# A change to a kernel

A Trainium2 kernel in Tile for eight cores. Each change is traced through the code before it is run; then its result is given, and at the end why.

## The inputs

From the reference program:

~~~python
kernel_name = 'mk_prb_d1_jaxref_r2_31404b'
~~~

The reference program's inputs, by name, type and shape, before any split over the cores:

~~~text
L0_attn_x: bfloat16 [4, 1024, 1024]
L0_attn_Wq: bfloat16 [1024, 1024]
L0_attn_Wv: bfloat16 [1024, 1024]
L0_attn_Wg: bfloat16 [1024, 1024]
L0_attn_Wo: bfloat16 [1024, 1024]
L0_attn_beta: bfloat16 [16]
L0_attn_ln_g: bfloat16 [1024]
L0_attn_ln_b: bfloat16 [1024]
L0_ffn_router_w: bfloat16 [64, 1024]
L0_ffn_w1: bfloat16 [64, 384, 1024]
L0_ffn_v1: bfloat16 [64, 384, 1024]
L0_ffn_w2: bfloat16 [64, 384, 1024]
~~~

## The kernel

This version passes the check below.

~~~python
from concourse import mybir
import concourse.bass as bass
from concourse.libnrt import PhysicalAddress, get_dma_mask_from_physical, logical_to_physical_core_id
BF = mybir.dt.bfloat16
F32 = mybir.dt.float32
I32 = mybir.dt.int32
U32 = mybir.dt.uint32
ALU = mybir.AluOpType
ACT = mybir.ActivationFunctionType
AX = mybir.AxisListType
GROUP = [list(range(8))]
D = 1024
NT = 512
NE = 64
EL = 8
F = 384
KB = 1024
SA = 192
SB = 320
CUT = 2 * SA
EARLY = 4 * CUT
def input_shard_spec():
    e = (("core_a", "core_b", "hbm"), None, None)
    return {"L0_ffn_w1": e, "L0_ffn_v1": e, "L0_ffn_w2": e}
def send_to_rank0(tc, cc, sends):
    for arm in tc.SwitchCoreId([mybir.EngineType.Pool]):
        r = arm.logical % 8
        phys = [logical_to_physical_core_id(arm.logical - r + q, arm.node_id_4, trn_type="TRN2") for q in range(8)]
        masks = [get_dma_mask_from_physical(p, phys[0]) for p in phys]
        if r:
            pa = PhysicalAddress.from_phys(phys[0], node_id=arm.node_id_4)
            for sem, (_, parts) in zip(cc.sems, sends):
                for land, src in parts:
                    cc.remote_dma(land[:, r, :], src, remote_sem=sem, pid=pa.pnc, routing_id=pa.rid,
                                  dma_engine_mask=masks[r])
        else:
            cc.wait_entry_barrier(synchronizes=[land for land, _ in sends])
            total = sum(bin(m).count("1") for m in masks[1:])
            for sem, (land, parts) in zip(cc.sems, sends):
                cc.wait_inc(sem, total * len(parts), acquire=[land])
def kernel(tc, ins, outs):
    import contextlib
    nc = tc.nc
    out2d = outs[0].rearrange("b s d -> (b s) d")
    x2d = ins["L0_attn_x"].rearrange("b s d -> (b s) d")
    rw, w1, v1, w2 = (ins["L0_ffn_" + n] for n in ("router_w", "w1", "v1", "w2"))
    ET = mybir.EngineType
    dense = nc.dram_tensor("dense", [EARLY + 128, D], BF)
    sync_dep = mybir.DependencyInfo(mybir.DependencyClass.Sync, mybir.DependencyReason.DATA)
    def after(later, earlier):
        tc.add_manual_dep(later.ins, earlier.ins.name, sync_dep)
    loads = []
    def ld(dst, src, depth=2, transpose=False):
        i = (nc.sync.dma_start_transpose if transpose else nc.sync.dma_start)(dst, src)
        if depth and len(loads) >= depth:
            after(i, loads[-depth])
        loads.append(i)
        return i
    with contextlib.ExitStack() as st:
        big = st.enter_context(tc.sbuf_pool(name="big", bufs=1))
        cst = st.enter_context(tc.sbuf_pool(name="cst", bufs=1))
        tmp = st.enter_context(tc.sbuf_pool(name="tmp", bufs=2))
        psA = st.enter_context(tc.psum_pool(name="psA", bufs=4))
        psH = st.enter_context(tc.psum_pool(name="psH", bufs=2))
        st.enter_context(tc.manual_schedule(engines={ET.PE, ET.SP, ET.Pool, ET.DVE, ET.Activation}))
        def at(kb, shape, dt, name):
            return big.tile(shape, dt, name=name, offset=int(kb * KB))
        def ct(shape, dt, name):
            return cst.tile(shape, dt, name=name)
        def psa():
            return psA.tile([128, 512], F32, name="ps", tag="a")
        pid = nc.sync.partition_id()
        rowa = nc.sync.snap((pid // 2) * 1024 + (pid % 2) * SA)
        rowb = nc.sync.snap((pid // 2) * 1024 + CUT + (pid % 2) * SB)
        xtok = [at(104 + 2 * k, [128, D], BF, f"xtok{k}") for k in range(4)]
        ld(xtok[0][:], x2d[bass.ds(rowa, 128), :], depth=0)
        ld(xtok[1][0:64, :], x2d[bass.ds(rowa + 128, 64), :], depth=0)
        ld(xtok[1][64:128, :], x2d[bass.ds(rowb, 64), :], depth=0)
        ld(xtok[2][:], x2d[bass.ds(rowb + 64, 128), :], depth=0)
        ld(xtok[3][:], x2d[bass.ds(rowb + 192, 128), :], depth=0)
        rws = at(44, [64, D], BF, "rws")
        ld(rws[:], rw[:, :], depth=0)
        def load_w(n, kb, depth):
            t = at(kb, [128, 8, D], BF, "w" + n)
            i = [ld(t[:, 4 * hf:4 * hf + 4, :],
                    ins["L0_attn_W" + n][hf * 512:(hf + 1) * 512, :].rearrange("(c p) n -> p c n", p=128), depth)
                 for hf in range(2)]
            return t, i
        beta = ct([128, 8], BF, "beta")
        b2 = ins["L0_attn_beta"].rearrange("(c two) -> two c", two=2)
        for hh in range(2):
            ld(beta[hh * 64:(hh + 1) * 64, :], b2[hh:hh + 1, :].to_broadcast([64, 8]), depth=0)
        Wv, _ = load_w("v", 72, 0)
        Wg, _ = load_w("g", 88, 3)
        lngb = ct([128, 2, 8], BF, "lngb")
        for i, n in enumerate(("ln_g", "ln_b")):
            ld(lngb[:, i, :], ins["L0_attn_" + n].rearrange("(c p) -> p c", p=128), depth=3)
        zt = at(46, [128, 1024], BF, "zt")
        nc.vector.memset(zt[:], 0.0)
        ones = ct([128, 128], BF, "ones")
        nc.vector.memset(ones[:], 1.0)
        nhalf = ct([128, 1], F32, "nhalf")
        nc.vector.memset(nhalf[:], -0.5)
        mskb = ct([128, 2, NE], BF, "mskb")
        nc.vector.memset(mskb[:], 0.0)
        zflat = dense[:, :].rearrange("r d -> (r d)")
        zsize = [262144] * 6 + [131072]
        zoff = [sum(zsize[:i]) for i in range(len(zsize))]
        def zero(z, eng):
            n = zsize[z]
            return eng(zflat[zoff[z]:zoff[z] + n].rearrange("(p a f) -> p a f", p=128, f=1024),
                       zt[:].unsqueeze(1).to_broadcast([128, n // 131072, 1024]))
        warm = ct([128, 1], F32, "warm")
        nc.scalar.activation(warm[:], nhalf[:], ACT.Exp)
        pidg = nc.gpsimd.partition_id()
        ident = ct([128, 128], BF, "ident")
        nc.gpsimd.affine_select(out=ident[:], in_=ones[:], pattern=[[1, 128]], compare_op=ALU.is_equal, fill=0.0,
                                base=0, channel_multiplier=-1)
        tri = ct([128, 128], BF, "tri")
        nc.gpsimd.affine_select(out=tri[:], in_=ones[:], pattern=[[1, 128]], compare_op=ALU.is_gt, fill=0.0,
                                base=0, channel_multiplier=-1)
        iq = ct([128, 256], F32, "iq")
        nc.gpsimd.iota(iq[:], pattern=[[1, 256]], base=0, channel_multiplier=0, allow_small_or_imprecise_dtypes=True)
        ip = ct([128, 1], F32, "ip")
        nc.gpsimd.iota(ip[:], pattern=[[0, 1]], base=0, channel_multiplier=1, allow_small_or_imprecise_dtypes=True)
        RH = ct([128, EL, 68], BF, "RH")
        nc.gpsimd.tensor_copy(RH[:, :, 65], ip[:].to_broadcast([128, EL]))
        nc.gpsimd.memset(RH[:, :, 66:67], 1.0)
        rst = at(172, [128, EL, 32], F32, "rst")
        nc.gpsimd.memset(rst[:], 1.0)
        nc.gpsimd.memset(rst[:, :, 0:1], 0.0)
        ipi = ct([128, 1], I32, "ipi")
        nc.vector.tensor_copy(ipi[:], ip[:])
        plo = ct([128, 1], I32, "plo")
        nc.vector.tensor_single_scalar(plo[:], ipi[:], 7, op=ALU.bitwise_and)
        plf = ct([128, 1], F32, "plf")
        nc.vector.tensor_copy(plf[:], plo[:])
        jm = ct([128, 8], F32, "jm")
        nc.vector.tensor_scalar(jm[:], iq[:, :8], plf[:], None, op0=ALU.is_equal)
        phi = ct([128, 1], F32, "phi")
        nc.vector.tensor_tensor(phi[:], ip[:], plf[:], op=ALU.subtract)
        nc.vector.tensor_scalar(phi[:], phi[:], 0.125, 120.0, op0=ALU.mult, op1=ALU.add)
        selw = ct([128, 256], BF, "selw")
        nc.vector.tensor_scalar(selw[:], iq[:], phi[:], None, op0=ALU.is_equal)
        top = ct([128, 1], F32, "top")
        nc.vector.tensor_single_scalar(top[:], ip[:], 64.0, op=ALU.is_ge)
        sel1 = []
        for h in range(2):
            a, b = SA // 8 * h + 16, CUT // 8 + SB // 8 * h - 8
            nc.vector.tensor_single_scalar(phi[:], phi[:], float(a - (120 if h == 0 else SA // 8 * (h - 1) + 16)), op=ALU.add)
            ph_ = ct([128, 1], F32, f"ph{h}")
            nc.vector.scalar_tensor_tensor(ph_[:], top[:], float(b - a), phi[:], op0=ALU.mult, op1=ALU.add)
            sel1.append(ct([128, 128], BF, f"sel1{h}"))
            nc.vector.tensor_scalar(sel1[h][:], iq[:, :128], ph_[:], None, op0=ALU.is_equal)
        nc.vector.tensor_single_scalar(RH[:, :, 67], ip[:].to_broadcast([128, EL]), float(CUT // 8), op=ALU.is_ge)
        mv = ct([128, 4, 2], F32, "mv")
        rstd = ct([128, 4], F32, "rstd")
        xn = at(112, [128, 4, D], BF, "xn")
        xT = at(36, [128, 8, NT], BF, "xT")
        xnT = at(128, [128, 8, NT], BF, "xnT")
        rwT = ct([128, 8, NE], BF, "rwT")
        def transpose8(dst, src, copy, pool=None, tag="a"):
            pt = (pool or psA).tile([128, 8, 128], BF, name="pt" + tag, tag=tag)
            for c in range(8):
                nc.tensor.transpose(pt[:, c, :], src[:, c * 128:(c + 1) * 128], ident[:])
            copy(dst, pt[:])
        def raw_t(k):
            transpose8(xT[:, :, k * 128:(k + 1) * 128], xtok[k], nc.scalar.copy, psH, "hv"[k % 2])
        def norm_t(k, copy):
            transpose8(xnT[:, :, k * 128:(k + 1) * 128], xn[:, k, :], copy)
        def stats(k):
            stt = tmp.tile([128, 2, 6], F32, name="stt")
            for hf in range(2):
                nc.vector.bn_stats(stt[:, hf, :], xtok[k][:, hf * 512:(hf + 1) * 512])
            nc.vector.bn_aggr(mv[:, k, :], stt[:].rearrange("p a b -> p (a b)"))
            ve = tmp.tile([128, 1], F32, name="ve")
            nc.vector.tensor_scalar_add(ve[:], mv[:, k, 1:2], 1e-5)
            nc.gpsimd.tensor_tensor(rstd[:, k:k + 1], ve[:], nhalf[:, 0:1], op=ALU.pow)
        def normalise(k):
            nc.vector.tensor_scalar(xn[:, k, :], xtok[k][:], mv[:, k, 0:1], rstd[:, k:k + 1],
                                    op0=ALU.subtract, op1=ALU.mult)
        lam = ct([128, 8], F32, "lam")
        raw_t(0)
        stats(0)
        raw_t(1)
        stats(1)
        normalise(0)
        norm_t(0, nc.scalar.copy)
        raw_t(2)
        stats(2)
        normalise(1)
        norm_t(1, nc.scalar.copy)
        nc.scalar.activation(lam[:], beta[:], ACT.Exp, scale=-1.0)
        raw_t(3)
        stats(3)
        normalise(2)
        norm_t(2, nc.scalar.copy)
        normalise(3)
        norm_t(3, nc.vector.tensor_copy)
        pt = psA.tile([128, 8, 128], BF, name="pt", tag="a")
        for c in range(8):
            nc.tensor.transpose(pt[:, c, :NE], rws[:, c * 128:(c + 1) * 128], ident[:64, :64])
        nc.scalar.copy(rwT[:], pt[:, :, :NE])
        nc.vector.tensor_scalar_add(lam[:], lam[:], 1.0)
        nc.vector.reciprocal(lam[:], lam[:])
        lp32 = at(0, [128, 8, 256], F32, "lp32")
        nc.gpsimd.tensor_copy(lp32[:, :, 0], lam[:])
        w = 1
        while w < 256:
            nc.gpsimd.tensor_tensor(lp32[:, :, w:2 * w], lp32[:, :, 0:w],
                                    lp32[:, :, w - 1:w].to_broadcast([128, 8, w]), op=ALU.mult)
            w *= 2
        lampow = at(136, [128, 8, SB], BF, "lampow")
        lend = ct([128, 2, 8], F32, "lend")
        nc.gpsimd.tensor_copy(lend[:, 0, :], lp32[:, :, SA - 1])
        nc.gpsimd.tensor_tensor(lend[:, 1, :], lp32[:, :, 255], lp32[:, :, 63], op=ALU.mult)
        nc.gpsimd.tensor_tensor(lampow[:, :, 256:SB], lp32[:, :, 0:64],
                                lp32[:, :, 255:256].to_broadcast([128, 8, 64]), op=ALU.mult)
        y = at(141, [128, 8, NT], BF, "y")
        segs = ((0, SA), (SA, NT))
        vps = {}
        def v_mm(c, d0, d1):
            if c not in vps:
                vps[c] = psa()
            for d in range(d0, d1):
                nc.tensor.matmul(vps[c][:], lhsT=Wv[:, d, c * 128:(c + 1) * 128], rhs=xnT[:, d, :],
                                 start=d == 0, stop=d == 7)
        def scan(c):
            for a, z in segs:
                nc.vector.tensor_tensor_scan(y[:, c, a:z], lam[:, c:c + 1].to_broadcast([128, z - a]),
                                             vps[c][:, a:z], 0.0, op0=ALU.mult, op1=ALU.add)
        psr = psH.tile([128, 4, NE], F32, name="psr", tag="h")
        pss_ = psH.tile([128, 512], F32, name="pss_", tag="v")
        for c in range(2):
            v_mm(c, 0, 4)
        for c in range(8):
            nc.tensor.matmul(pss_[:, :NE], lhsT=ones[:], rhs=rwT[:, c, :], start=c == 0, stop=c == 7)
        srw = ct([128, NE], F32, "srw")
        nc.vector.tensor_copy(srw[:], pss_[:, :NE])
        for k in range(4):
            for c in range(8):
                nc.tensor.matmul(psr[:, k, :], lhsT=xT[:, c, k * 128:(k + 1) * 128], rhs=rwT[:, c, :],
                                 start=c == 0, stop=c == 7)
        for c in range(2):
            v_mm(c, 4, 8)
        for c in range(2, 4):
            v_mm(c, 0, 8)
        nm = ct([128, 4], F32, "nm")
        nc.vector.tensor_single_scalar(nm[:], mv[:, :, 0], -1.0, op=ALU.mult)
        lg = at(8, [128, 4, NE], F32, "lg")
        m8 = ct([128, 4, 8], F32, "m8")
        rep = at(9, [128, 4, NE], F32, "rep")
        msk = at(10, [128, 4, NE], F32, "msk")
        ex = at(11, [128, 4, NE], F32, "ex")
        bi = ct([128, 4], F32, "bi")
        sm = ct([128, 4], F32, "sm")
        for k in range(4):
            nc.vector.scalar_tensor_tensor(lg[:, k, :], srw[:], nm[:, k:k + 1], psr[:, k, :], op0=ALU.mult, op1=ALU.add)
        for k in range(4):
            nc.vector.max(m8[:, k, :], lg[:, k, :])
        nc.vector.scalar_tensor_tensor(bi[:], m8[:, :, 0], -1.0, rstd[:], op0=ALU.mult, op1=ALU.mult)
        for k in range(4):
            nc.scalar.activation(ex[:, k, :], lg[:, k, :], ACT.Exp, bias=bi[:, k:k + 1], scale=rstd[:, k:k + 1])
        for k in range(4):
            nc.vector.match_replace(rep[:, k, :], m8[:, k, :], lg[:, k, :], -3.0e38)
        nc.vector.tensor_tensor(msk[:], rep[:], lg[:], op=ALU.not_equal)
        nc.vector.tensor_tensor(ex[:], ex[:], msk[:], op=ALU.mult)
        nc.vector.tensor_reduce(sm[:], ex[:], axis=AX.X, op=ALU.add)
        nc.vector.reciprocal(sm[:], sm[:])
        for k in range(4):
            nc.vector.tensor_scalar(ex[:, k, :], ex[:, k, :], sm[:, k:k + 1], 1e-30, op0=ALU.mult, op1=ALU.max)
        Gs = ct([128, 8, 4, EL], BF, "Gs")
        nc.vector.tensor_tensor(Gs[:].rearrange("p s k e -> p k s e"), ex[:].rearrange("p k (s e) -> p k s e", s=8),
                                msk[:].rearrange("p k (s e) -> p k s e", s=8), op=ALU.mult)
        Gr = ct([128, 8, 4 * EL], BF, "Gr")
        with tc.collective(replica_groups=GROUP, shared_outs=[Gr[:]], sems=1) as cc:
            n = cc.remote_dma_broadcast_einops(Gr[:], Gs[:].rearrange("p s k e -> p s (k e)"), remote_sem=cc.sems[0],
                                               rearrange="R p S f -> S p R f")
            sent = cc.last_trigger
            cc.wait_inc(cc.sems[0], n, acquire=[Gr[:]])
        nc.scalar.copy(mskb[:, 0, :], msk[:, 0, :])
        nc.scalar.copy(mskb[0:64, 1, :], msk[0:64, 1, :])
        Wq, wq_i = load_w("q", 54, 2)
        after(wq_i[0], sent)
        ew = {}
        def load_e(e, transposes=True, rest=True):
            o = (e % 4) * 18
            if rest:
                ew[e, 2] = at(o + 12, [128, 3, D], BF, f"w2s{e}")
                ld(ew[e, 2][:], w2[e].rearrange("(a p) d -> p a d", p=128))
            if transposes:
                for i, (kb, src) in enumerate(((o, w1), (o + 6, v1))):
                    ew[e, i] = at(kb, [128, 8, F], BF, f"w{i}T{e}")
                    ld(ew[e, i][:], src[e], transpose=True)
        for z in range(7):
            zero(z, ld)
        load_e(0, transposes=False)
        load_e(1, transposes=False)
        gate = at(149, [128, 8, NT], BF, "gate")
        def gates(c):
            ps = psa()
            for d in range(8):
                nc.tensor.matmul(ps[:], lhsT=Wg[:, d, c * 128:(c + 1) * 128], rhs=xnT[:, d, :],
                                 start=d == 0, stop=d == 7)
            nc.scalar.activation(gate[:, c, :], ps[:], ACT.Silu)
        for c in range(8):
            scan(c)
            if c < 4:
                v_mm(c + 4, 0, 8)
        rg = at(48, [128, 8, 8, 32], BF, "rg")
        Grv = Gr[:].rearrange("p (b h) (k e) -> p k h b e", h=2, k=4)
        for j in range(8):
            o = [rg[:, h * 4:h * 4 + 4, j, :].rearrange("p k (b e) -> p k b e", b=4) for h in range(2)]
            for h in range(2):
                nc.scalar.activation(o[h], Grv[:, :, h, :, :], ACT.Copy, scale=jm[:, j:j + 1])
        nc.scalar.copy(lampow[:, :, 0:256], lp32[:])
        psG = psH.tile([128, 512], F32, name="psG", tag="h")
        for i, (h, k) in enumerate((h, k) for h in range(2) for k in range(4)):
            o = 120 - (SA // 8 * h if k == 0 else CUT // 8 + SB // 8 * h + 16 * k - 24)
            nc.tensor.matmul(psG[:, :256], lhsT=sel1[h][:] if k == 1 else selw[:, o:o + 128],
                             rhs=rg[:, h * 4 + k, :, :].rearrange("p j f -> p (j f)"), start=i == 0, stop=i == 7)
        ends = ct([128, 80], F32, "ends")
        nc.vector.tensor_copy(ends[:, 0:8], y[:, :, SA - 1])
        nc.vector.tensor_copy(ends[:, 8:16], y[:, :, NT - 1])
        ps = psa()
        for k in range(2):
            nc.tensor.matmul(ps[:, :NE], lhsT=ones[:], rhs=mskb[:, k, :], start=k == 0, stop=k == 1)
        nc.vector.tensor_copy(ends[:, 16:80], ps[:, :NE])
        eall = ct([128, 8, 80], F32, "eall")
        with tc.collective(replica_groups=GROUP, shared_outs=[eall[:]], sems=1) as cc:
            n = cc.remote_dma_broadcast_einops(eall[:], ends[:], remote_sem=cc.sems[0], repeat="R p f -> S p R f")
            cc.wait_inc(cc.sems[0], n, acquire=[eall[:]])
        Gt = at(52, [128, 32, EL], F32, "Gt")
        nc.vector.tensor_copy(Gt[:].rearrange("p j e -> p (j e)"), psG[:, :256])
        Ge = Gt[:].rearrange("p j e -> p e j")
        mk = at(53, [128, EL, 32], F32, "mk")
        nc.vector.tensor_single_scalar(mk[:], Ge, 0.0, op=ALU.is_gt)
        nc.scalar.copy(RH[:, :, 32:64], Ge)
        rel = at(171, [128, EL, 32], F32, "rel")
        nc.vector.tensor_tensor_scan(rel[:].rearrange("p e j -> p (e j)"), rst[:].rearrange("p e j -> p (e j)"),
                                     mk[:].rearrange("p e j -> p (e j)"), 0.0, op0=ALU.mult, op1=ALU.add)
        tot = ct([128, EL], BF, "tot")
        nc.vector.tensor_copy(tot[:], rel[:, :, 31])
        nc.scalar.copy(RH[:, :, 0:32], rel[:])
        ps = psa()
        nc.tensor.matmul(ps[:, :EL], lhsT=tri[:], rhs=tot[:], start=True, stop=True)
        gates(0)
        cpr = ct([128, EL], F32, "cpr")
        nc.vector.tensor_copy(cpr[:], ps[:, :EL])
        cin = ct([128, EL], F32, "cin")
        nc.vector.tensor_tensor(cin[:], cpr[:], tot[:], op=ALU.add)
        nc.vector.tensor_single_scalar(RH[:, :, 64], cpr[:], 200.0, op=ALU.min)
        ohb = at(8, [128, EL, 128], BF, "ohb")
        def onehot(e):
            oh = tmp.tile([128, 128], F32, name="oh")
            nc.vector.tensor_scalar(oh[:], iq[:, :128], cpr[:, e:e + 1], None, op0=ALU.is_ge)
            nc.vector.scalar_tensor_tensor(ohb[:, e, :], iq[:, :128], cin[:, e:e + 1], oh[:], op0=ALU.is_lt,
                                           op1=ALU.mult)
        slots = ct([128, EL, 68], F32, "slots")
        gates(1)
        for e in range(EL):
            onehot(e)
        gates(2)
        for hf in range(2):
            ps = psa()
            for e4 in range(4):
                e = hf * 4 + e4
                nc.tensor.matmul(ps[:, e4 * 68:(e4 + 1) * 68], lhsT=ohb[:, e, :], rhs=RH[:, e, :], start=True, stop=True)
            nc.vector.tensor_copy(slots[:, hf * 4:hf * 4 + 4, :].rearrange("p e f -> p (e f)"), ps[:, :272])
        qr = ct([128, EL], F32, "qr")
        nc.vector.tensor_tensor(qr[:], ip[:].to_broadcast([128, EL]), slots[:, :, 64], op=ALU.subtract)
        le = at(169, [128, EL, 32], F32, "le")
        nc.vector.tensor_tensor(le[:], slots[:, :, 0:32], qr[:].unsqueeze(2).to_broadcast([128, EL, 32]), op=ALU.is_le)
        cnt = ct([128, EL], F32, "cnt")
        nc.vector.tensor_reduce(cnt[:], le[:], axis=AX.X, op=ALU.add)
        ci = ct([128, EL], I32, "ci")
        nc.vector.tensor_copy(ci[:], cnt[:])
        cb = ct([128, EL], I32, "cb")
        nc.vector.tensor_single_scalar(cb[:], ci[:], 3, op=ALU.bitwise_and)
        bfl = ct([128, EL], F32, "bfl")
        nc.vector.tensor_copy(bfl[:], cb[:])
        xr = ct([128, EL], F32, "xr")
        nc.vector.tensor_tensor(xr[:], cnt[:], bfl[:], op=ALU.subtract)
        nc.vector.tensor_single_scalar(xr[:], xr[:], 0.25, op=ALU.mult)
        nc.vector.scalar_tensor_tensor(xr[:], slots[:, :, 65], 8.0, xr[:], op0=ALU.mult, op1=ALU.add)
        nc.vector.scalar_tensor_tensor(xr[:], bfl[:], 1024.0, xr[:], op0=ALU.mult, op1=ALU.add)
        xi = ct([128, EL], U32, "xi")
        nc.vector.tensor_copy(xi[:], xr[:])
        xgr, xgT = {}, {}
        def gather(e):
            xgr[e] = at(112 + 2 * e, [128, D], BF, f"xg{e}")
            nc.gpsimd.indirect_dma_start(out=xgr[e][:], out_offset=None, in_=x2d,
                                         in_offset=bass.IndirectOffsetOnAxis(ap=xi[:, e:e + 1], axis=0))
        rs_ = {}
        def token_stats(e):
            xg = xgr[e]
            st6 = tmp.tile([128, 2, 6], F32, name="st6")
            for hf in range(2):
                nc.vector.bn_stats(st6[:, hf, :], xg[:, hf * 512:(hf + 1) * 512])
            mv2 = tmp.tile([128, 2], F32, name="mv2")
            nc.vector.bn_aggr(mv2[:], st6[:].rearrange("p a b -> p (a b)"))
            ve = tmp.tile([128, 1], F32, name="ve")
            nc.vector.tensor_scalar_add(ve[:], mv2[:, 1:2], 1e-5)
            rs = tmp.tile([128, 1], F32, name="rs")
            nc.gpsimd.tensor_tensor(rs[:], ve[:], nhalf[:, 0:1], op=ALU.pow)
            rs_[e] = (mv2, rs)
        def token_norm(e):
            xg, (mv2, rs) = xgr[e], rs_[e]
            nb = tmp.tile([128, 1], F32, name="nb")
            nc.vector.scalar_tensor_tensor(nb[:], mv2[:, 0:1], -1.0, rs[:], op0=ALU.mult, op1=ALU.mult)
            nc.scalar.activation(xg[:], xg[:], ACT.Identity, bias=nb[:], scale=rs[:])
        def token_t(e):
            xgT[e] = at(157 + 2 * e, [128, 8, 128], BF, f"xgT{e}")
            transpose8(xgT[e][:], xgr[e], nc.scalar.copy)
        bsel = ct([128, 2, 16], F32, "bsel")
        par = nc.gpsimd.snap((pidg // 2) * 2)
        nc.gpsimd.tensor_copy(bsel[:], eall[:, bass.ds(par, 2), 0:16])
        hf_ = ct([128, 1], F32, "hf_")
        nc.gpsimd.tensor_copy(hf_[:], iq[:, bass.ds(pidg % 2, 1)])
        for e in range(EL):
            gather(e)
        S = [bsel[:, 0, 0:8]]
        for g, (cc_, o) in enumerate(((1, 0), (0, 8))):
            t = ct([128, 8], F32, f"S{g}")
            nc.vector.tensor_tensor(t[:], lend[:, g, :], S[-1], op=ALU.mult)
            nc.vector.tensor_tensor(t[:], t[:], bsel[:, cc_, o:o + 8], op=ALU.add)
            S.append(t[:])
        cry = ct([128, 2, 8], F32, "cry")
        nc.vector.tensor_scalar(cry[:, 0, :], S[0], hf_[:], None, op0=ALU.mult)
        dS = ct([128, 8], F32, "dS")
        nc.vector.tensor_tensor(dS[:], S[2], S[1], op=ALU.subtract)
        nc.vector.scalar_tensor_tensor(cry[:, 1, :], dS[:], hf_[:], S[1], op0=ALU.mult, op1=ALU.add)
        def carry(c):
            for g, (a, z) in enumerate(segs):
                nc.vector.scalar_tensor_tensor(y[:, c, a:z], lampow[:, c, 0:z - a], cry[:, g, c:c + 1], y[:, c, a:z],
                                               op0=ALU.mult, op1=ALU.add)
        for c in range(3, 8):
            gates(c)
        for c in range(8):
            carry(c)
        ye, hT = {}, {}
        def hidden(e):
            ph = psH.tile([128, 512], F32, name="ph", tag="h")
            pv = psH.tile([128, 512], F32, name="pv", tag="v")
            for i, pt in enumerate((ph, pv)):
                for a in range(3):
                    for d in range(8):
                        nc.tensor.matmul(pt[:, a * 128:(a + 1) * 128], lhsT=ew[e, i][:, d, a * 128:(a + 1) * 128],
                                         rhs=xgT[e][:, d, :], start=d == 0, stop=d == 7)
            sl = tmp.tile([128, F], BF, name="sl")
            nc.scalar.activation(sl[:], ph[:, :F], ACT.Silu)
            hT[e] = tmp.tile([128, F], BF, name="hT")
            nc.vector.tensor_tensor(hT[e][:], pv[:, :F], sl[:], op=ALU.mult)
        load_e(0, rest=False)
        load_e(1, rest=False)
        load_e(2)
        Wo, _ = load_w("o", 72, 2)
        pss = psH.tile([128, 512], F32, name="pss", tag="h")
        psq = psH.tile([128, 512], F32, name="psq", tag="v")
        y2s = {}
        acc = [at(173 + 2 * i, [128, NT], F32, f"acc{i}") for i in range(2)]
        accb = [at(177 + i, [128, NT], BF, f"accb{i}") for i in range(2)]
        def sums(c):
            for i, (t, p) in enumerate(((y[:, c, :], pss), (y2s[c][:], psq))):
                if c in (1, 2, 3, 4, 5):
                    nc.gpsimd.tensor_tensor(acc[i][:], (y[:, 0, :], y2s[0][:])[i] if c == 1 else acc[i][:], t, op=ALU.add)
                if c == 5:
                    nc.gpsimd.tensor_copy(accb[i][:], acc[i][:])
                if c > 5:
                    nc.tensor.matmul(p[:], lhsT=ones[:], rhs=t, start=c == 6, stop=False)
                if c == 7:
                    nc.tensor.matmul(p[:], lhsT=ones[:], rhs=accb[i][:], start=False, stop=True)
        for c in range(8):
            ps = psa()
            for d in range(8):
                nc.tensor.matmul(ps[:], lhsT=Wq[:, d, c * 128:(c + 1) * 128], rhs=xnT[:, d, :],
                                 start=d == 0, stop=d == 7)
            nc.vector.tensor_tensor(y[:, c, :], ps[:], y[:, c, :], op=ALU.mult)
            y2s[c] = tmp.tile([128, NT], BF, name="y2", tag="t3", bufs=3)
            nc.scalar.activation(y2s[c][:], y[:, c, :], ACT.Square)
            token_stats(c)
            if c >= 1:
                token_norm(c - 1)
                sums(c - 1)
            if c >= 2:
                token_t(c - 2)
            if c == 3:
                le2 = at(170, [128, EL, 32], F32, "le2")
                qr1 = ct([128, EL], F32, "qr1")
                nc.vector.tensor_scalar_add(qr1[:], qr[:], 1.0)
                nc.vector.tensor_tensor(le2[:], slots[:, :, 0:32], qr1[:].unsqueeze(2).to_broadcast([128, EL, 32]),
                                        op=ALU.is_equal)
                nc.vector.tensor_tensor(le2[:], le2[:], slots[:, :, 32:64], op=ALU.mult)
                wsl = ct([128, EL], F32, "wsl")
                nc.vector.tensor_reduce(wsl[:], le2[:], axis=AX.X, op=ALU.add)
                nc.vector.tensor_tensor(wsl[:], wsl[:], slots[:, :, 66], op=ALU.mult)
                late = ct([128, EL], F32, "late")
                nc.vector.tensor_tensor(late[:], slots[:, :, 66], slots[:, :, 67], op=ALU.mult)
                early = ct([128, EL], F32, "early")
                nc.vector.tensor_tensor(early[:], slots[:, :, 66], late[:], op=ALU.subtract)
                def dest(valid, width, base, spare, name):
                    sp = ct([128, 1], F32, name + "s")
                    nc.vector.tensor_scalar_add(sp[:], ip[:], float(spare))
                    dr = ct([128, EL], F32, name + "f")
                    nc.vector.scalar_tensor_tensor(dr[:], bfl[:], float(width - 1024), xr[:], op0=ALU.mult, op1=ALU.add)
                    nc.vector.tensor_scalar(dr[:], dr[:], sp[:], float(base), op0=ALU.subtract, op1=ALU.subtract)
                    nc.vector.tensor_tensor(dr[:], dr[:], valid[:], op=ALU.mult)
                    nc.vector.tensor_scalar(dr[:], dr[:], sp[:], None, op0=ALU.add)
                    di = ct([128, EL], U32, name)
                    nc.vector.tensor_copy(di[:], dr[:])
                    return di
                di = dest(early, CUT, 0, EARLY, "di")
        token_norm(7)
        token_t(6)
        sums(7)
        token_t(7)
        lng = ct([128, 2, 8], F32, "lng")
        nc.vector.tensor_copy(lng[:], lngb[:])
        mean = at(120, [128, NT], F32, "mean")
        nc.vector.tensor_single_scalar(mean[:], pss[:], 1.0 / D, op=ALU.mult)
        meanb = at(126, [128, NT], BF, "meanb")
        nc.scalar.copy(meanb[:], mean[:])
        m2 = at(124, [128, NT], F32, "m2")
        nc.vector.tensor_tensor(m2[:], mean[:], mean[:], op=ALU.mult)
        R = at(122, [128, NT], F32, "R")
        nc.vector.scalar_tensor_tensor(R[:], psq[:], 1.0 / D, m2[:], op0=ALU.mult, op1=ALU.subtract)
        nc.vector.tensor_scalar(R[:], R[:], 0.0, 1e-5, op0=ALU.max, op1=ALU.add)
        nc.scalar.activation(R[:], R[:], ACT.Sqrt)
        hidden(0)
        nc.vector.reciprocal(R[:], R[:])
        def apply_ln(c0):
            t3 = {}
            for c in (c0, c0 + 1):
                t1 = at(124 + c % 2, [128, NT], BF, f"t1{c}")
                nc.vector.tensor_tensor(t1[:], y[:, c, :], meanb[:], op=ALU.subtract)
                nc.vector.tensor_tensor(t1[:], t1[:], R[:], op=ALU.mult)
                t3[c] = tmp.tile([128, NT], BF, name="t3", tag="t3", bufs=3)
                nc.scalar.activation(t3[c][:], t1[:], ACT.Identity, bias=lng[:, 1, c:c + 1], scale=lng[:, 0, c:c + 1])
            for c in (c0, c0 + 1):
                nc.vector.tensor_tensor(y[:, c, :], t3[c][:], gate[:, c, :], op=ALU.mult)
        def output(e):
            ye[e] = at(157 + 2 * e, [128, D], BF, f"ye{e}")
            for n in range(2):
                ps = psa()
                for a in range(3):
                    nc.tensor.matmul(ps[:], lhsT=hT[e][:, a * 128:(a + 1) * 128],
                                     rhs=ew[e, 2][:, a, n * 512:(n + 1) * 512], start=a == 0, stop=a == 2)
                nc.scalar.activation(ye[e][:, n * 512:(n + 1) * 512], ps[:], ACT.Copy, scale=wsl[:, e:e + 1])
            nc.gpsimd.indirect_dma_start(out=dense[:, :],
                                         out_offset=bass.IndirectOffsetOnAxis(ap=di[:, e:e + 1], axis=0),
                                         in_=ye[e][:], in_offset=None, compute_op=ALU.add)
        ot = at(112, [128, 4, D], BF, "ot")
        def project(k, n, stop=True):
            ps = psa()
            for d in range(8):
                nc.tensor.matmul(ps[:], lhsT=y[:, d, k * 128:(k + 1) * 128], rhs=Wo[:, d, n * 512:(n + 1) * 512],
                                 start=d == 0, stop=stop and d == 7)
            return ps
        def add_to(k, n, ps, other, rows=128):
            nc.vector.tensor_tensor(ot[:rows, k, n * 512:(n + 1) * 512], ps[:rows, :],
                                    other[:rows, n * 512:(n + 1) * 512], op=ALU.add)
        def load_t(e):
            o = (e % 4) * 18
            for i, (kb, src) in enumerate(((o, w1), (o + 6, v1))):
                ew[e, i] = at(kb, [128, 8, F], BF, f"w{i}T{e}")
                ld(ew[e, i][:], src[e], transpose=True)
        def load_2(e):
            ew[e, 2] = at((e % 4) * 18 + 12, [128, 3, D], BF, f"w2s{e}")
            ld(ew[e, 2][:], w2[e].rearrange("(a p) d -> p a d", p=128))
        def project_to(k):
            for n in range(2):
                add_to(k, n, project(k, n), xtok[k])
        load_t(3)
        load_2(3)
        for e in range(1, EL):
            hidden(e)
            if e < 7:
                output(e - 1)
            if e + 3 < EL:
                load_t(e + 3)
                if e + 3 == 5:
                    load_2(5)
                elif e + 3 == 4:
                    load_2(4)
                elif e + 3 == 7:
                    load_2(6)
                    load_2(7)
            if e <= 2:
                apply_ln(4 * e - 4)
                apply_ln(4 * e - 2)
            if e in (3, 4):
                project_to(e - 1)
        la2 = at(88, [128, 8, D], BF, "la2")
        la3 = at(120, [128, 8, D], BF, "la3")
        la1 = at(149, [128, 8, 512], BF, "la1")
        issued0 = ct([128, 2], BF, "issued0")
        for i in range(2):
            nc.gpsimd.tensor_copy(issued0[:, i:i + 1], ew[7, i][:, 0, 0:1])
        with tc.collective(replica_groups=GROUP, shared_outs=[la2[:], la3[:]], sems=2, stream="to0",
                           alternate_barrier_sems=True) as cc:
            send_to_rank0(tc, cc, [(la2[:], [(la2, ot[:, 2, :])]), (la3[:], [(la3, ot[:, 3, :])])])
        output(6)
        output(7)
        mo0 = at(0, [128, 8, D], BF, "mo0")
        mo1 = at(18, [64, 8, D], BF, "mo1")
        with tc.collective(replica_groups=GROUP, shared_outs=[mo0[:], mo1[:]], sems=2) as cc:
            dv = dense[0:EARLY, :].rearrange("(s r) d -> s r d", s=8)
            for i, (m, a, z) in enumerate(((mo0, 0, 128), (mo1, 128, 192))):
                n = cc.remote_dma_broadcast_einops(m[:], dv[:, a:z, :], remote_sem=cc.sems[i],
                                                   rearrange="R S p d -> S p R d")
                cc.wait_inc(cc.sems[i], n, acquire=[m[:]])
        project_to(1)
        with tc.collective(replica_groups=GROUP, shared_outs=[la1[:]], sems=1, stream="to0",
                           alternate_barrier_sems=True) as cc:
            send_to_rank0(tc, cc, [
                (la1[:], [(la1[64 * n:64 * n + 64], ot[64:128, 1, 512 * n:512 * n + 512]) for n in range(2)])])
        def write_out(row, rows, src):
            return nc.sync.dma_start(out2d[row:row + rows, :], src, cond=(pid == 0))
        def write_half(row, p0, la):
            w_ = [write_out(row(0), 64, ot[p0:p0 + 64, 1, :])]
            for h in range(2):
                b0 = 1 - h
                r = row(2 * b0 + h)
                for n in range(2):
                    dst = out2d.rearrange("(b s) (n f) -> n s b f", b=4, n=2)[n, r - 1024 * b0:r - 1024 * b0 + 64, b0:, :]
                    w_.append(nc.sync.dma_start(dst, la[64 * n:64 * n + 64, 2 * b0 + h::2, :], cond=(pid == 0)))
            return w_
        ra = lambda c: (c // 2) * 1024 + (c % 2) * SA
        rb = lambda c: (c // 2) * 1024 + CUT + (c % 2) * SB
        ws = []
        for k, la in ((2, la2), (3, la3)):
            ws += [write_out(rb(c) + 64 + 128 * (k - 2), 128, la[:, c, :] if c else ot[:, k, :]) for c in range(8)]
        ws += write_half(rb, 64, la1)
        p0s = [project(0, n, stop=False) for n in range(2)]
        for n in range(2):
            for r in range(8):
                nc.tensor.matmul(p0s[n][:], lhsT=ident[:], rhs=mo0[:, r, n * 512:(n + 1) * 512], start=False, stop=r == 7)
            add_to(0, n, p0s[n], xtok[0])
        for n in range(2):
            ps = psa()
            for r in range(8):
                nc.tensor.matmul(ps[0:64, :], lhsT=ident[0:64, 0:64], rhs=mo1[:, r, n * 512:(n + 1) * 512],
                                 start=r == 0, stop=r == 7)
            add_to(1, n, ps, ot[:, 1, :], rows=64)
        lb0 = at(36, [128, 8, D], BF, "lb0")
        lb1 = at(52, [128, 8, 512], BF, "lb1")
        with tc.collective(replica_groups=GROUP, shared_outs=[lb0[:], lb1[:]], sems=2, stream="to0",
                           alternate_barrier_sems=True) as cc:
            send_to_rank0(tc, cc, [
                (lb0[:], [(lb0, ot[:, 0, :])]),
                (lb1[:], [(lb1[64 * n:64 * n + 64], ot[0:64, 1, 512 * n:512 * n + 512]) for n in range(2)])])
        for c in range(8):
            write_out(ra(c), 128, lb0[:, c, :] if c else ot[:, 0, :])
        write_half(lambda c: ra(c) + 128, 0, lb1)
~~~

## The check

Each version is built for the chip and then run in the instruction-level simulator with its race detector on. The run must end, and the outputs must be finite and agree with the reference within bounds. A version can fail by a data race, a semaphore race, a deadlock, NaN or inf, wrong values, a read of memory that it has not written, or a refusal by the build. The simulator fills memory that was never written with NaN and refuses most reads of bytes that still belong to an earlier tile. Tile gives a tile its slot at its first write; tiles of one tag take their slots in the order in which the code first writes them, while other ready work may be reordered; a deadlock over slots is found when the kernel is built.

## Change 1, to the kernel above

~~~diff
--- before.py
+++ after.py
@@ -22,21 +22,21 @@
 def input_shard_spec():
     e = (("core_a", "core_b", "hbm"), None, None)
     return {"L0_ffn_w1": e, "L0_ffn_v1": e, "L0_ffn_w2": e}
-def send_to_rank0(tc, cc, sends):
+def send_to_rank0(tc, cc, sends, sems):
     for arm in tc.SwitchCoreId([mybir.EngineType.Pool]):
         r = arm.logical % 8
         phys = [logical_to_physical_core_id(arm.logical - r + q, arm.node_id_4, trn_type="TRN2") for q in range(8)]
         masks = [get_dma_mask_from_physical(p, phys[0]) for p in phys]
         if r:
             pa = PhysicalAddress.from_phys(phys[0], node_id=arm.node_id_4)
-            for sem, (_, parts) in zip(cc.sems, sends):
+            for sem, (_, parts) in zip(sems, sends):
                 for land, src in parts:
                     cc.remote_dma(land[:, r, :], src, remote_sem=sem, pid=pa.pnc, routing_id=pa.rid,
                                   dma_engine_mask=masks[r])
         else:
             cc.wait_entry_barrier(synchronizes=[land for land, _ in sends])
             total = sum(bin(m).count("1") for m in masks[1:])
-            for sem, (land, parts) in zip(cc.sems, sends):
+            for sem, (land, parts) in zip(sems, sends):
                 cc.wait_inc(sem, total * len(parts), acquire=[land])
 def kernel(tc, ins, outs):
     import contextlib
@@ -104,7 +104,7 @@
         mskb = ct([128, 2, NE], BF, "mskb")
         nc.vector.memset(mskb[:], 0.0)
         zflat = dense[:, :].rearrange("r d -> (r d)")
-        zsize = [262144] * 6 + [131072]
+        zsize = [131072] * 13
         zoff = [sum(zsize[:i]) for i in range(len(zsize))]
         def zero(z, eng):
             n = zsize[z]
@@ -280,8 +280,6 @@
             cc.wait_inc(cc.sems[0], n, acquire=[Gr[:]])
         nc.scalar.copy(mskb[:, 0, :], msk[:, 0, :])
         nc.scalar.copy(mskb[0:64, 1, :], msk[0:64, 1, :])
-        Wq, wq_i = load_w("q", 54, 2)
-        after(wq_i[0], sent)
         ew = {}
         def load_e(e, transposes=True, rest=True):
             o = (e % 4) * 18
@@ -292,8 +290,11 @@
                 for i, (kb, src) in enumerate(((o, w1), (o + 6, v1))):
                     ew[e, i] = at(kb, [128, 8, F], BF, f"w{i}T{e}")
                     ld(ew[e, i][:], src[e], transpose=True)
-        for z in range(7):
-            zero(z, ld)
+        for z in range(8):
+            zero(z, lambda d, s_: ld(d, s_, 4))
+        Wq, _ = load_w("q", 54, 3)
+        for z in range(8, 13):
+            zero(z, lambda d, s_: ld(d, s_, 4))
         load_e(0, transposes=False)
         load_e(1, transposes=False)
         gate = at(149, [128, 8, NT], BF, "gate")
@@ -342,9 +343,9 @@
         tot = ct([128, EL], BF, "tot")
         nc.vector.tensor_copy(tot[:], rel[:, :, 31])
         nc.scalar.copy(RH[:, :, 0:32], rel[:])
+        gates(0)
         ps = psa()
         nc.tensor.matmul(ps[:, :EL], lhsT=tri[:], rhs=tot[:], start=True, stop=True)
-        gates(0)
         cpr = ct([128, EL], F32, "cpr")
         nc.vector.tensor_copy(cpr[:], ps[:, :EL])
         cin = ct([128, EL], F32, "cin")
@@ -361,6 +362,7 @@
         for e in range(EL):
             onehot(e)
         gates(2)
+        gates(3)
         for hf in range(2):
             ps = psa()
             for e4 in range(4):
@@ -434,7 +436,7 @@
             for g, (a, z) in enumerate(segs):
                 nc.vector.scalar_tensor_tensor(y[:, c, a:z], lampow[:, c, 0:z - a], cry[:, g, c:c + 1], y[:, c, a:z],
                                                op0=ALU.mult, op1=ALU.add)
-        for c in range(3, 8):
+        for c in range(4, 8):
             gates(c)
         for c in range(8):
             carry(c)
@@ -479,11 +481,12 @@
             y2s[c] = tmp.tile([128, NT], BF, name="y2", tag="t3", bufs=3)
             nc.scalar.activation(y2s[c][:], y[:, c, :], ACT.Square)
             token_stats(c)
+            if c >= 2:
+                token_norm(c - 2)
             if c >= 1:
-                token_norm(c - 1)
                 sums(c - 1)
-            if c >= 2:
-                token_t(c - 2)
+            if 4 <= c:
+                token_t(c - 4)
             if c == 3:
                 le2 = at(170, [128, EL, 32], F32, "le2")
                 qr1 = ct([128, EL], F32, "qr1")
@@ -510,28 +513,27 @@
                     nc.vector.tensor_copy(di[:], dr[:])
                     return di
                 di = dest(early, CUT, 0, EARLY, "di")
-        token_norm(7)
-        token_t(6)
         sums(7)
-        token_t(7)
         lng = ct([128, 2, 8], F32, "lng")
         nc.vector.tensor_copy(lng[:], lngb[:])
-        mean = at(120, [128, NT], F32, "mean")
+        mean = at(173, [128, NT], F32, "mean")
         nc.vector.tensor_single_scalar(mean[:], pss[:], 1.0 / D, op=ALU.mult)
-        meanb = at(126, [128, NT], BF, "meanb")
+        meanb = at(138, [128, NT], BF, "meanb")
         nc.scalar.copy(meanb[:], mean[:])
-        m2 = at(124, [128, NT], F32, "m2")
+        m2 = at(175, [128, NT], F32, "m2")
         nc.vector.tensor_tensor(m2[:], mean[:], mean[:], op=ALU.mult)
-        R = at(122, [128, NT], F32, "R")
+        R = at(136, [128, NT], F32, "R")
         nc.vector.scalar_tensor_tensor(R[:], psq[:], 1.0 / D, m2[:], op0=ALU.mult, op1=ALU.subtract)
         nc.vector.tensor_scalar(R[:], R[:], 0.0, 1e-5, op0=ALU.max, op1=ALU.add)
         nc.scalar.activation(R[:], R[:], ACT.Sqrt)
         hidden(0)
+        token_norm(6)
         nc.vector.reciprocal(R[:], R[:])
+        token_norm(7)
         def apply_ln(c0):
             t3 = {}
             for c in (c0, c0 + 1):
-                t1 = at(124 + c % 2, [128, NT], BF, f"t1{c}")
+                t1 = at(139 + c % 2, [128, NT], BF, f"t1{c}")
                 nc.vector.tensor_tensor(t1[:], y[:, c, :], meanb[:], op=ALU.subtract)
                 nc.vector.tensor_tensor(t1[:], t1[:], R[:], op=ALU.mult)
                 t3[c] = tmp.tile([128, NT], BF, name="t3", tag="t3", bufs=3)
@@ -574,81 +576,75 @@
         load_2(3)
         for e in range(1, EL):
             hidden(e)
-            if e < 7:
-                output(e - 1)
+            if e <= 4:
+                token_t(e + 3)
+            if e == 6:
+                la2 = at(88, [128, 8, D], BF, "la2")
+                la3 = at(120, [128, 8, D], BF, "la3")
+                la1 = at(149, [128, 8, 512], BF, "la1")
+                issued0 = ct([128, 2], BF, "issued0")
+                for i in range(2):
+                    nc.gpsimd.tensor_copy(issued0[:, i:i + 1], ew[7, i][:, 0, 0:1])
+                with tc.collective(replica_groups=GROUP, shared_outs=[la2[:], la3[:]], sems=2, stream="to0",
+                                   alternate_barrier_sems=True) as cc:
+                    send_to_rank0(tc, cc, [(la2[:], [(la2, ot[:, 2, :])]), (la3[:], [(la3, ot[:, 3, :])])],
+                                  cc.sems)
+            output(e - 1)
             if e + 3 < EL:
                 load_t(e + 3)
-                if e + 3 == 5:
-                    load_2(5)
-                elif e + 3 == 4:
-                    load_2(4)
-                elif e + 3 == 7:
-                    load_2(6)
-                    load_2(7)
+                for i in {4: (4,), 5: (5,), 7: (6, 7)}.get(e + 3, ()):
+                    load_2(i)
             if e <= 2:
                 apply_ln(4 * e - 4)
                 apply_ln(4 * e - 2)
             if e in (3, 4):
                 project_to(e - 1)
-        la2 = at(88, [128, 8, D], BF, "la2")
-        la3 = at(120, [128, 8, D], BF, "la3")
-        la1 = at(149, [128, 8, 512], BF, "la1")
-        issued0 = ct([128, 2], BF, "issued0")
-        for i in range(2):
-            nc.gpsimd.tensor_copy(issued0[:, i:i + 1], ew[7, i][:, 0, 0:1])
-        with tc.collective(replica_groups=GROUP, shared_outs=[la2[:], la3[:]], sems=2, stream="to0",
+        output(7)
+        HD = D // 2
+        mo = [at(0, [128, 8, HD], BF, "mo0"), at(8, [128, 8, HD], BF, "mo1"), at(18, [64, 8, D], BF, "mo2")]
+        with tc.collective(replica_groups=GROUP, shared_outs=[m[:] for m in mo], sems=3) as cc:
+            dv = dense[0:EARLY, :].rearrange("(s r) d -> s r d", s=8)
+            for i, (a, z, c0, c1) in enumerate(((0, 128, 0, HD), (0, 128, HD, D), (128, SA, 0, D))):
+                n = cc.remote_dma_broadcast_einops(mo[i][:], dv[:, a:z, c0:c1], remote_sem=cc.sems[i],
+                                                   rearrange="R S p d -> S p R d")
+                cc.wait_inc(cc.sems[i], n, acquire=[mo[i][:]])
+        writes = []
+        def write(dst, src):
+            i = nc.sync.dma_start(dst, src, cond=(pid == 0))
+            if len(writes) >= 2:
+                after(i, writes[-2])
+            writes.append(i)
+        def write_ranks(row0, rows, la, own, c0=0, c1=D):
+            write(out2d[row0:row0 + rows, c0:c1], own)
+            o4 = outs[0].rearrange("b s d -> s b d")
+            step = SA if row0 < CUT else SB
+            write(o4[row0:row0 + rows, 1:, c0:c1], la[:, 2::2, :])
+            write(o4[row0 + step:row0 + step + rows, :, c0:c1], la[:, 1::2, :])
+        write_ranks(CUT + 64, 128, la2, ot[:, 2, :])
+        write_ranks(CUT + 192, 128, la3, ot[:, 3, :])
+        project_to(1)
+        lb = [at(36, [128, 8, HD], BF, "lb0"), at(44, [128, 8, HD], BF, "lb1"), at(52, [128, 8, HD], BF, "lb2")]
+        with tc.collective(replica_groups=GROUP, shared_outs=[la1[:]] + [l[:] for l in lb], sems=4, stream="to0",
                            alternate_barrier_sems=True) as cc:
-            send_to_rank0(tc, cc, [(la2[:], [(la2, ot[:, 2, :])]), (la3[:], [(la3, ot[:, 3, :])])])
-        output(6)
-        output(7)
-        mo0 = at(0, [128, 8, D], BF, "mo0")
-        mo1 = at(18, [64, 8, D], BF, "mo1")
-        with tc.collective(replica_groups=GROUP, shared_outs=[mo0[:], mo1[:]], sems=2) as cc:
-            dv = dense[0:EARLY, :].rearrange("(s r) d -> s r d", s=8)
-            for i, (m, a, z) in enumerate(((mo0, 0, 128), (mo1, 128, 192))):
-                n = cc.remote_dma_broadcast_einops(m[:], dv[:, a:z, :], remote_sem=cc.sems[i],
-                                                   rearrange="R S p d -> S p R d")
-                cc.wait_inc(cc.sems[i], n, acquire=[m[:]])
-        project_to(1)
-        with tc.collective(replica_groups=GROUP, shared_outs=[la1[:]], sems=1, stream="to0",
-                           alternate_barrier_sems=True) as cc:
-            send_to_rank0(tc, cc, [
-                (la1[:], [(la1[64 * n:64 * n + 64], ot[64:128, 1, 512 * n:512 * n + 512]) for n in range(2)])])
-        def write_out(row, rows, src):
-            return nc.sync.dma_start(out2d[row:row + rows, :], src, cond=(pid == 0))
-        def write_half(row, p0, la):
-            w_ = [write_out(row(0), 64, ot[p0:p0 + 64, 1, :])]
-            for h in range(2):
-                b0 = 1 - h
-                r = row(2 * b0 + h)
-                for n in range(2):
-                    dst = out2d.rearrange("(b s) (n f) -> n s b f", b=4, n=2)[n, r - 1024 * b0:r - 1024 * b0 + 64, b0:, :]
-                    w_.append(nc.sync.dma_start(dst, la[64 * n:64 * n + 64, 2 * b0 + h::2, :], cond=(pid == 0)))
-            return w_
-        ra = lambda c: (c // 2) * 1024 + (c % 2) * SA
-        rb = lambda c: (c // 2) * 1024 + CUT + (c % 2) * SB
-        ws = []
-        for k, la in ((2, la2), (3, la3)):
-            ws += [write_out(rb(c) + 64 + 128 * (k - 2), 128, la[:, c, :] if c else ot[:, k, :]) for c in range(8)]
-        ws += write_half(rb, 64, la1)
-        p0s = [project(0, n, stop=False) for n in range(2)]
+            def halves(la, p0):
+                return [(la[64 * n:64 * n + 64], ot[p0:p0 + 64, 1, HD * n:HD * n + HD]) for n in range(2)]
+            send_to_rank0(tc, cc, [(la1[:], halves(la1, 64))], cc.sems[0:1])
+            p0s = [project(0, n, stop=False) for n in range(2)]
+            for n in range(2):
+                for r in range(8):
+                    nc.tensor.matmul(p0s[n][:], lhsT=ident[:], rhs=mo[n][:, r, :], start=False, stop=r == 7)
+                add_to(0, n, p0s[n], xtok[0])
+                send_to_rank0(tc, cc, [(lb[n][:], [(lb[n], ot[:, 0, HD * n:HD * n + HD])])], cc.sems[1 + n:2 + n])
+            for n in range(2):
+                ps = psa()
+                for r in range(8):
+                    nc.tensor.matmul(ps[0:64, :], lhsT=ident[0:64, 0:64], rhs=mo[2][:, r, n * 512:(n + 1) * 512],
+                                     start=r == 0, stop=r == 7)
+                add_to(1, n, ps, ot[:, 1, :], rows=64)
+            send_to_rank0(tc, cc, [(lb[2][:], halves(lb[2], 0))], cc.sems[3:4])
         for n in range(2):
-            for r in range(8):
-                nc.tensor.matmul(p0s[n][:], lhsT=ident[:], rhs=mo0[:, r, n * 512:(n + 1) * 512], start=False, stop=r == 7)
-            add_to(0, n, p0s[n], xtok[0])
+            write_ranks(CUT, 64, la1[64 * n:64 * n + 64], ot[64:128, 1, n * HD:n * HD + HD], n * HD, n * HD + HD)
         for n in range(2):
-            ps = psa()
-            for r in range(8):
-                nc.tensor.matmul(ps[0:64, :], lhsT=ident[0:64, 0:64], rhs=mo1[:, r, n * 512:(n + 1) * 512],
-                                 start=r == 0, stop=r == 7)
-            add_to(1, n, ps, ot[:, 1, :], rows=64)
-        lb0 = at(36, [128, 8, D], BF, "lb0")
-        lb1 = at(52, [128, 8, 512], BF, "lb1")
-        with tc.collective(replica_groups=GROUP, shared_outs=[lb0[:], lb1[:]], sems=2, stream="to0",
-                           alternate_barrier_sems=True) as cc:
-            send_to_rank0(tc, cc, [
-                (lb0[:], [(lb0, ot[:, 0, :])]),
-                (lb1[:], [(lb1[64 * n:64 * n + 64], ot[0:64, 1, 512 * n:512 * n + 512]) for n in range(2)])])
-        for c in range(8):
-            write_out(ra(c), 128, lb0[:, c, :] if c else ot[:, 0, :])
-        write_half(lambda c: ra(c) + 128, 0, lb1)
+            write_ranks(0, 128, lb[n], ot[:, 0, n * HD:n * HD + HD], n * HD, n * HD + HD)
+        for n in range(2):
+            write_ranks(128, 64, lb[2][64 * n:64 * n + 64], ot[0:64, 1, n * HD:n * HD + HD], n * HD, n * HD + HD)
~~~

### Trace

1. Hunks, in order.
 - `send_to_rank0` takes a `sems` argument in place of `cc.sems`.
 - `zsize` becomes 13 pieces of 131072.
 - The Wq load moves after eight zeros, loses `after(wq_i[0], sent)` and gets depth 3. Zeros get depth 4.
 - `gates(0)` moves before the `tri` matmul; `gates(3)` moves before the slots matmuls (psA tag `a`).
 - In the q loop, `token_norm` lags by 2 and `token_t` by 4 (tmp tags `mv2`, `rs`, `nb`; psA).
 - `mean`, `meanb`, `m2`, `R` and `t1` move to 173, 138, 175, 136 and 139/140. `token_norm(6)` and `token_norm(7)` follow `hidden(0)`.
 - `token_t(4..7)`, the la2/la3 collective and every `output` but the last enter the expert loop.
 - mo is split in three, lb in three, the last two to-0 collectives merge, and the output writes are rewritten with `write_ranks`.

2. Zeros. EARLY+128 = 4·384+128 = 1664 rows of 1024, so 1703936 elements; 13·131072 = 1703936. The old list gives 6·262144+131072, the same. The broadcast shape becomes [128,1,1024], which the old seventh piece already had.

3. Does anything wait for every zero? The sequence is z6, z7, q0, q1, z8..z12, then two w2 loads. The chain gives z11 waits q1, z12 waits z8, w2s0 waits z11 and w2s1 waits z12. Nothing in the chain waits for z9 or z10. The scatter into `dense` must then be ordered by access tracking. The kernel already needs that tracking: the broadcast from `dv` reads `dense` after `output(7)`'s indirect DMA with no hand-written dependency. The tracked write-after-write on `dense[:, :]` covers z9 and z10.

4. Wq at 54..70 KiB. Gt (52) and mk (53) end at 54, and w2s0 (12..18) and w2s1 (30..36) are elsewhere. Losing `after(..., sent)` removes only a delay; Wq is read only in the q loop, where its write is tracked.

5. Gates moves. The `tri` matmul's psA tile now comes after `gates(0)`. The tile of `gates(0)` frees when ACT runs Silu, which sits after `nc.scalar.copy(RH[:, :, 0:32], rel[:])`; that copy needs only DVE's scan, which waits for neither gate. `gates(3)` precedes slots on PE, and `range(4, 8)` drops its old trip, so each gate is computed once.

6. q loop, tmp slots. `tmp` is opened with `bufs=2`. `token_stats` makes `mv2 = tmp.tile([128, 2], F32, name="mv2")` and `rs` with the same pool default; neither has a `bufs=` override, unlike `y2` with `bufs=3`. They live in `rs_[e]` until `token_norm(e)` reads them in `nb` on DVE (and `rs` again in ACT Identity).

7. Before the change, trip c ran `token_stats(c)` and then `token_norm(c - 1)`. At c=1: mv2 of 0 and 1 are live, then norm(0) frees 0. At c=2: stats(2) takes slot 0. Two live tiles, two slots.

8. After the change:
 - c=0: `token_stats(0)` writes mv2#0 in slot 0.
 - c=1: `token_stats(1)` writes mv2#1 in slot 1. No norm, since `if c >= 2`.
 - c=2: `token_stats(2)` issues `nc.vector.bn_aggr(mv2[:], ...)`, the first write of mv2#2. It needs mv2#0 released. The last reader of mv2#0 is `nc.vector.scalar_tensor_tensor(nb[:], mv2[:, 0:1], -1.0, rs[:], ...)` in `token_norm(0)`, called after `token_stats(2)` in the same trip.

 Both are on DVE. So DVE's bn_aggr(2) waits for a release that needs a later DVE instruction.

9. Could the later read be moved ahead? `nb` for 0 is ready early, so free scheduling could hoist it. But the kernel enters `tc.manual_schedule(engines={ET.PE, ET.SP, ET.Pool, ET.DVE, ET.Activation})`, which names DVE, so code order is the engine's order. The t3 tag fits this: y2s[2] is written before `sums(1)` reads y2s[0], and that tag has three slots. The Trainium skill (PSUM page) states that the VectorE queue is strict FIFO, so nothing passes the stuck instruction at run time either.

10. Do other names separate the slots? `name="mv2"` is identical on every call, so all eight calls share one tag. The `rs` tile has the same three-live pattern: Pool's pow for c=2 waits for norm(0)'s readers, which sit behind the stuck bn_aggr. `st6` and `ve` are consumed within `token_stats`, so they do not add to it.

11. Later placements. lampow [128,8,320] BF is 5120 B, 136..141; its last read is `carry(7)`, before R, meanb and t1. acc at 173..177 is last read by the copy to `accb` at sums(5), before `mean` and `m2`. xgT4..7 are transposed at e=1..4 and first read by `hidden(4..7)`, so each is ready in time. `token_norm(7)` precedes them all.

12. Expert loop. `output(e-1)` precedes `load_2(e+3)`, so w2 of slot (e-1)%4 is read before reuse; e=4 runs `output(3)` before `load_2(7)` at 66. At e=6 la3 (120..136) covers xg4..7, last read by `token_t(7)` at e=4, and xnT, finished in the q loop. ew[7] was loaded at e=4, so `issued0` has a source. hT has two live tiles with two slots.

13. Tail. mo tiles at 0, 8 and 18 lie on experts 4 and 5, finished by then. lb at 36, 44 and 52 covers experts 6 and 7 up to 60, read before `output(7)` ends. `write_ranks(CUT + 64, ...)` sends even ranks 2, 4, 6 to batches 1..3 and odd ranks to row + 320, matching the old `rb`; rows 0 and 128 use step 192, matching `ra`. `cc.wait_entry_barrier` now runs four times on rank 0 inside one collective; its body is not printed, so that point stays open.

14. Forecast. The cycle of step 8 is certain from the printed order, arises at c=2 and does not depend on data. A slot deadlock is found when the kernel is built, ahead of any run-time doubt from step 13. The residual uncertainty is whether `manual_schedule` really fixes DVE's order at that point. The expected result is a deadlock over the `mv2` slots.

Verdict before the run: it deadlocks (chance of passing: 8 in 100).

### Result

The version deadlocked.

~~~text
concourse.bass_interp.DeadlockException: Deadlock detected!
Tile mv2_869 (needed by I-870, InstBNStatsAggregate from kernel.py::403) is waiting for a slot of tag 'mv2' (without tag= or offset=, a tile's tag is its name) of pool 'tmp' (bufs=2); all of that tag's slots are held by mv2_827, mv2_848.
Tile w0T3_1155 (needed by I-1156, InstDmaTransposeAnt from kernel.py::54) is waiting for a slot of tag 'offset=55296 bytes=6144 bufs=1 align_bytes=32' of pool 'big' (bufs=1); live tiles on the bytes of that tag's free slots: wq_468.
If the tiles on a line above must be live at the same time, raise bufs= for their tag or give some of them another tag.
If tiles on the same bytes must be live at the same time, give one of them other bytes, for example with offset= or a larger ring window.
Core 0, ins I-872, InstTensorScalarPtr from kernel.py::405 deadlocked waiting for instruction I-870, InstBNStatsAggregate from kernel.py::403 to complete in instruction I-872
Core 0, ins I-874, InstTensorTensor from kernel.py::407 deadlocked waiting for instruction I-872, InstTensorScalarPtr from kernel.py::405 to complete in instruction I-874
Core 0, ins I-876, InstTensorScalarPtr from kernel.py::412 deadlocked waiting for instruction I-872, InstTensorScalarPtr from kernel.py::405 to start in instruction I-876
Core 0, ins I-877, InstActivation from kernel.py::413 deadlocked waiting for instruction I-876, InstTensorScalarPtr from kernel.py::412 to complete in instruction I-877
Core 0, ins I-878, InstTensorTensor from kernel.py::468 deadlocked waiting for instruction I-874, InstTensorTensor from kernel.py::407 to start in instruction I-878
Core 0, ins I-879, InstTensorTensor from kernel.py::468 deadlocked waiting for instruction I-878, InstTensorTensor from kernel.py::468 to start in instruction I-879
Core 0, ins I-889, InstTensorTensor from kernel.py::480 deadlocked waiting for instruction I-876, InstTensorScalarPtr from kernel.py::412 to start in instruction I-889
[cut]
~~~

## Trying a fix

Step 8 of the trace found this fault: I-870 is the `bn_aggr` of `token_stats(2)`, and `mv2_827` and `mv2_848` are the tiles of trips 0 and 1. Step 10's `rs` follows it. Both tags need three slots; the `w0T3_1155` wait on `wq_468` is downstream.

~~~diff
--- before.py
+++ after.py
@@ -400,9 +400,9 @@
             for hf in range(2):
                 nc.vector.bn_stats(st6[:, hf, :], xg[:, hf * 512:(hf + 1) * 512])
-            mv2 = tmp.tile([128, 2], F32, name="mv2")
+            mv2 = tmp.tile([128, 2], F32, name="mv2", bufs=3)
             nc.vector.bn_aggr(mv2[:], st6[:].rearrange("p a b -> p (a b)"))
             ve = tmp.tile([128, 1], F32, name="ve")
             nc.vector.tensor_scalar_add(ve[:], mv2[:, 1:2], 1e-5)
-            rs = tmp.tile([128, 1], F32, name="rs")
+            rs = tmp.tile([128, 1], F32, name="rs", bufs=3)
             nc.gpsimd.tensor_tensor(rs[:], ve[:], nhalf[:, 0:1], op=ALU.pow)
             rs_[e] = (mv2, rs)
~~~

Three slots hold trips c-2, c-1 and c until `token_norm(c - 2)` frees the oldest before trip c+1, so every later trip closes too. After trip 7 only tiles 6 and 7 live on. The added slots hold 8 and 4 bytes of data per partition. The deadlock may have hidden a refusal or race in the merged tail collective, where `wait_entry_barrier` is called four times on rank 0 and compute sits between the sends; that is the main risk. Chance of passing: 77 in 100.

The patched version passed the check.

The run confirms that three slots for `mv2` and for `rs` clear the build and the check; the patched version was not run on a chip. The patch cures the fault for the check and gives up only a little SBUF, since the lag of two trips stays. No run widened one tag alone, and the printed code does not bear out the try's sentence that both tags need three slots. `rs` is first written on Pool. With two `rs` slots and three `mv2` slots, Pool's pow of trip 2 would wait for the readers of the first `rs` tile, which are the `nb` instruction on DVE and the Identity on ACT, and neither of them waits for that pow. Calling `token_norm(c - 2)` before `token_stats(c)` is another place to mend.

## Why change 1 failed

The check's rules give a tile its slot at its first write. That the slot is freed only after the tile's last reader fits the holders that the message lists. On an engine named in `tc.manual_schedule(engines=...)`, a first write can never go if the slot that it needs is held by a tile which a later instruction of that same engine still reads. After the change, `bn_aggr` of trip 2 is such a write, since the `nb` instruction of `token_norm(0)` follows it on DVE. Before the change, `token_norm(c - 1)` ran in every trip from c=1, so the older of two tiles was freed before the next trip's first write.

On a chip. The build stops while the instructions are being ordered, so no program exists and nothing reaches a chip.

The trace in hindsight. The forecast of a deadlock was right. Step 8 decided it, with step 6 supplying the two slots and step 9 the fixed DVE order.

Step 10 goes too far where it gives `rs` the same three-live pattern. Pool's pow of trip 2 is held up here because the `ve` that it reads and the readers that it waits for both sit behind the stuck `bn_aggr`. Its own first write is on another engine than those readers and would close no cycle over two slots.

Step 12 holds for the loads it names but leaves one out: at e=4, `e + 3` is 7, so `load_2(6)` is issued along with `load_2(7)`; it replaces expert 2's tile, read by `output(2)` at e=3.

Step 1 is inexact where it has every `output` but the last enter the expert loop: `output(0)` to `output(5)` were already there under `if e < 7`, and only `output(6)` enters.

The patched version leaves the tail as it is and passed, which settles for the check step 13's open point about `cc.wait_entry_barrier` running four times.

To carry over. When a change makes a consumer lag its producer by more loop trips, recount the live tiles of every tag passed between them against `bufs`. Count the new tile as live beside the old one if its first write comes before a read of the old tile in the fixed order of one engine, or if that read waits for the write in some other way.
